# A change to a kernel

A Trainium2 kernel in raw Bass. Each change is traced through the code before it is run; then its result is given, and at the end why.

## The inputs

From the reference program:

~~~python
kernel_name = 'mk_cond_resid_d4_seqx_r4_27de65'
~~~

The reference program's inputs, by name, type and shape:

~~~text
x: float32 [8, 256, 1024]
condB_codebook: float32 [8]
itok_B_0_7: int32 [8]
itok_B_0_23: int32 [8]
itok_B_0_15: int32 [8]
L0_cond_weight: float32 [1024, 1024]
L0_cond_scale_log: float32 [1024, 8, 1]
L0_cond_lora_A: float32 [64, 1024]
L0_cond_lora_B: float32 [1024, 64]
L1_cond_W: float32 [1024, 1024]
L1_cond_Wr: float32 [8, 1024]
L1_cond_A: float32 [8, 16, 1024]
L1_cond_B: float32 [8, 1024, 16]
L2_cond_W: float32 [1024, 1024]
L2_cond_b: float32 [1024]
L2_cond_lora_As: float32 [32, 1024, 16]
L2_cond_lora_Bs: float32 [32, 16, 1024]
L3_cond_weight: float32 [16, 1024, 1024]
~~~

## The kernel

This version passes the check below. Parts that the changes do not touch are left out, as marked.

~~~python
from contextlib import ExitStack
import concourse.bass as bass
from concourse import mybir
F32 = mybir.dt.float32
F32R = mybir.dt.float32r
I32 = mybir.dt.int32
ALU = mybir.AluOpType
ACT = mybir.ActivationFunctionType
AX_X = mybir.AxisListType.X
P = 128
D = 1024
KT = D // P
NB = 8
TB = 256
TG = 512
G = NB * TB // TG
NE = 8
R1 = 16
ER = NE * R1
R0 = 64
R2 = 16
NL = 8
U0 = D
A0 = U0 + NB * R2
EC = A0 + ER + NE
EW = EC + R2 + 8
ES = EC + 8
TW = ER + NE + R2
SLOT = [7 if i == 1 else 3 + i // 2 if i % 2 else i // 2 for i in range(NB)]
TILE_AT = [A0, A0 - R2]
A_AT, WR_AT, NOW_AT = [0, R2], [ER, R2 + ER], [ER + NE, 0]
LEFT = [(0, 384), (384, 512), (896, 256)]
RIGHT = [(0, 384), (384, 512), (896, 392)]
assert sum(LEFT[2]) == A0 and sum(RIGHT[2]) == EC
CHUNK_OF = [0, 0, 0, 1, 1, 1, 1, 2]
W2_ORDER = [(2, 3, 1, 0), (0, 1, 2, 3), (0,)]
RAW = 4
WARM_UP = (8, 1, 1)
DVE_DIAG = 1
LEVELS = NL - 1
PAIRS = KT // 2
ROUNDS = LEVELS + 5
CHUNKS = ([(0, m, c) for c in range(3) for m in range(2)] + [(0, m, c) for m in range(2, KT) for c in range(3)]
          + [(1, m, c) for m in range(KT) for c in ((2, 0, 1) if m == KT - 1 else (0, 1, 2))])
N1 = 3 * KT
TILE_DONE = [max(n for n, (s, m, _) in enumerate(CHUNKS) if (s, m) == divmod(i, KT)) + 1 for i in range(2 * KT)]
HALF_K, TB2 = KT // 2, TB
E_OPS = ["A11", "S1", "S2", "S4", "S3", "A12", "A22"]
X_OPS = ["B11", "B12", "B21", "B22", "T1", "T2", "T3", "T4"]
PRODUCTS = [("A11", "B11", 0), ("S1", "T1", 2), ("S2", "T2", 0), ("S4", "B22", 2), ("S3", "T3", 0), ("A12", "B21", 4),
            ("A22", "T4", 0)]
NP = len(PRODUCTS)
BR_AFTER = {2: 1, 4: 2}
BR_BANK = [1, 4, 1]
CHUNK_BANK = [0, 2, 3, 5, 0, 2] + [(n + 3) % 6 for n in range(6, 2 * N1)]
LORA_EARLY = [0, 1, 4, 5, 2, 3, 6, 7]
LORA_AFTER = {8: 8, 9: 9, 11: 10, 12: 11, 15: 12, 16: 13, 18: 14, 19: 15}
ROUNDS_FIRST = 8
ROUNDS_IN = {2: 5, 3: 4, 4: 5, 5: 4, 6: 4, 7: 0, 8: 2, 9: 5, 10: 5, 11: 5, 12: 1}
assert ROUNDS_FIRST + sum(ROUNDS_IN.values()) == PAIRS * ROUNDS
def lora_number(u):
    return LORA_EARLY.index(u) if u in LORA_EARLY else u
def lora_bank(u):
    return LORA_EARLY.index(u) if u in LORA_EARLY else 6 + u % 2
def chunk_number(step, m, c):
    return CHUNKS.index((step, m, c))
def phase1_plan():
    beats = iter([("beat", p, r) for p in range(PAIRS) for r in range(ROUNDS)])
    def some(n):
        return [next(beats) for _ in range(n)]
    def deltas(*units):
        return [("delta", u) for u in units]
# ... lines 73 to 106 left out
def build(nc, x, cb, lang, id2, id3, w0, scale_log, lora_a, lora_bt, w1, wrt, at, bcat,
          w2t, b, las, lbs, w3t, y):
    plan = phase1_plan()
    with ExitStack() as ctx:
        def sb(name, shape, dt):
            return ctx.enter_context(nc.sbuf_tensor(name, shape, dt))
        def sem(name):
            return ctx.enter_context(nc.semaphore(name))
        with ExitStack() as whole:
            def place(name, shape):
                return whole.enter_context(nc.sbuf_tensor(name, shape, F32))
# ... lines 118 to 126 left out
        x_both = sb("x_both", [P, KT, D], F32R)
# ... lines 128 to 154 left out
        ps = ctx.enter_context(nc.psum_tensor("ps", [P, 8, 512], F32))
# ... lines 156 to 160 left out
        def lo_slot(of, i):
            return of[:, i, :].rearrange("p (k t) -> p k t", t=TB2)
        def pair_slot(of, i):
            return of[:, 2 * i:2 * i + 2, :].rearrange("p a (c t) -> p (a c) t", t=TB2)
        x_whole = {op: lo_slot(w0_w, i) for i, op in enumerate(X_OPS)}
        x_lo = {op: lo_slot(x_both, i) for i, op in enumerate(X_OPS)}
        x_hi = {"B11": lo_slot(x_pair, 0), "B12": lo_slot(x_pair, 1), "B21": pair_slot(ring_hi, 0),
                "B22": pair_slot(ring_lo, 0), "T1": pair_slot(ring_hi, 1), "T2": pair_slot(ring_lo, 1)}
        x_hi["T3"], x_hi["T4"] = x_hi["B12"], x_hi["T1"]
        def x3_block(of, at, o, j):
            return of[:, at + 1024 * (2 * o + j):at + 1024 * (2 * o + j + 1)].rearrange("p (k t) -> p k t", t=TB2)
        x3_hi = [[x3_block(mid, 0, o, j) for j in range(2)] for o in range(2)]
        x3_lo = [[x3_block(mid, 4096, o, j) for j in range(2)] for o in range(2)]
        x3_sum = [[x3_block(mid_w, 4096, o, j) for j in range(2)] for o in range(2)]
        weight = [[e_lo_w[:, 4 * k:4 * k + 4, 512 * o:512 * (o + 1)] for k in range(2)] for o in range(2)]
        slot_hi = [e_hi[:, 4 * i:4 * i + 4, 0:512] for i in range(2)]
# ... lines 177 to 180 left out
        s3_whole = tmp[:, :, :]
        e_whole = {"A11": weight[0][0], "S1": s1_whole, "S2": s2_whole, "S4": s4_whole, "S3": s3_whole,
                   "A12": weight[0][1], "A22": weight[1][1]}
        w3_ring_hi = [e_hi[:, 4 + i, 0:512] for i in range(4)]
# ... lines 185 to 194 left out
        def ring(of, i):
            return of[:, 2 * (i % 2):2 * (i % 2) + 2, :].rearrange("p a (c t) -> p (a c) t", t=P)
        def delta_of(p):
            return raw[:, 2 * (p % 2):2 * (p % 2) + 2, :].rearrange("p a (c t) -> p (a c) t", t=2 * P)
# ... lines 199 to 201 left out
        def w1_raw(m):
            return w0_w[:, 6 + m % 2, :].rearrange("p (k t) -> p k t", t=P)
        def w0_raw(m):
            return w0_w[:, m, :].rearrange("p (k t) -> p k t", t=P)
# ... lines 206 to 267 left out
        op_lo = sem("op_lo")
        prod = sem("prod")
        c_copy = sem("c_copy")
        c_sum = sem("c_sum")
# ... lines 272 to 278 left out
        bs_done = sem("bs_done")
        t_done = sem("t_done")
        gate = sem("gate")
        e_exp = sem("e_exp")
# ... lines 283 to 298 left out
        y_free = sem("y_free")
# ... lines 300 to 304 left out
        SET_END, BIAS_END = 19, 4
        HALF = [slice(0, 512), slice(512, D)]
        Y_BANKS = [[4, 0, 5, 1], [6, 2, 7, 3]]
        W3_CREDIT, BS_CREDIT = 2 * RAW, 2
        GATE_STEPS, GATE_DV = 21, 14
        def w2_piece(c, kk):
            c0, w = LEFT[c]
            return slice(2 * kk, KT if c == 2 else 2 * kk + 2), slice(c0, min(c0 + w, D))
        def w2_diagonals(c, kk):
            return [k for k in range(KT) if CHUNK_OF[k] == c and (c == 2 or k // 2 == kk) and k != DVE_DIAG]
        def w2_diag_count(c, kk):
            order = [(i, j) for i in range(3) for j in W2_ORDER[i]]
            return sum(len(w2_diagonals(*piece)) for piece in order[:order.index((c, kk)) + 1])
        def step_of(p, r, i):
            return 2 * (ROUNDS * p + r) + i + 1
        def add_of(p, level, i):
            return 2 * ((LEVELS - 1) * p + level - 1) + i + 1
        def load_w2(queue, c, kk):
            ks, cols = w2_piece(c, kk)
            queue.dma_start(e_lo_w[:, ks, cols],
                         w2t[ks.start * P:ks.stop * P, cols].rearrange("(k p) c -> p k c", p=P)
                         ).then_inc(s_w2[4 * c + kk], 16)
        def load_lora_a(queue, h):
            queue.dma_start(xraw[0:R0, 1, HALF[h]], lora_a[:, HALF[h]]).then_inc(s_lora_a[h], 16)
        @block.sync
        def _(sp):
            def load_w1(m):
                if m >= 2:
                    sp.wait_ge(ring_down, m - 1)
                sp.dma_start(w1_raw(m), w1[:, m * P:(m + 1) * P].rearrange("(k p) c -> p k c", p=P)
                             ).then_inc(s_w1[m % 2], 16)
            def load_bcat(kk):
                ks = slice(2 * kk, 2 * kk + 2)
                sp.dma_start(bcat_raw[:, ks, :], bcat[:, 2 * kk * P:2 * (kk + 1) * P].rearrange("p (k t) -> p k t", t=P)
                             ).then_inc(s_bcat[kk], 16)
            def load_w0(m):
                sp.dma_start(w0_raw(m), w0[:, m * P:(m + 1) * P].rearrange("(k p) c -> p k c", p=P)
                             ).then_inc(s_w0[m], 16)
            load_lora_a(sp, 0)
            sp.dma_start(xraw[0:R0, 0, HALF[1]], lora_bt[:, HALF[1]]).then_inc(s_lora_b[1], 16)
            for kk in W2_ORDER[0][:2]:
                load_w2(sp, 0, kk)
            load_bcat(W2_ORDER[0][0])
            sp.dma_start(w1_raw(0)[:, 0:4, :], w1[0:512, 0:P].rearrange("(k p) c -> p k c", p=P)).then_inc(s_w1[0], 16)
            load_bcat(W2_ORDER[0][1])
            for kk in W2_ORDER[0][2:]:
                load_w2(sp, 0, kk)
                load_bcat(kk)
            load_w1(1)
            for kk in range(4):
                load_w2(sp, 1, kk)
            load_lora_a(sp, 1)
            sp.dma_start(scl[:, :, :], scale_log).then_inc(s_scale, 16)
            sp.dma_start(cbt[:, 0, :], cb.rearrange("(o n) -> o n", o=1).to_broadcast([P, NL])
                         ).then_inc(s_scale, 16)
            load_w2(sp, 2, 0)
            sp.dma_start(ids_sb[0:1, 0, :], id2.rearrange("(o n) -> o n", o=1)).then_inc(s_ids, 16)
            sp.dma_start(ids_sb[0:1, 1, :], id3.rearrange("(o n) -> o n", o=1)).then_inc(s_ids, 16)
            load_w0(0)
            load_w0(1)
            sp.wait_ge(s_ids, 32)
            for i in range(NB):
                a = sp.value_load(ids_sb[0:1, 0, i:i + 1], min_val=0, max_val=las.shape[0] - 1)
                sp.dma_start(as_raw[:, SLOT[i] * P:(SLOT[i] + 1) * P],
                             las[bass.ds(a, 1)].rearrange("a p c -> p (a c)")).then_inc(s_as, 16)
            load_w1(2)
            sp.dma_start(a_raw, at.rearrange("p (k t) -> p k t", t=P)).then_inc(s_a, 16)
            load_w0(2)
            load_w0(3)
            sp.dma_start(wr_raw[:, :, :], wrt).then_inc(s_a, 16)
            sp.dma_start(lang_i[:, :], lang.rearrange("(o n) -> o n", o=1).to_broadcast([P, NB])
                         ).then_inc(s_small, 16)
            sp.dma_start(bias_col[:, :], b).then_inc(s_small, 16)
            for m in range(3, KT):
                load_w1(m)
                if m == 3:
                    sp.wait_ge(as_lo, 1)
                    load_w0(4)
                if m == 4:
                    sp.wait_ge(a_lo, 2)
                    load_w0(5)
            for m in (6, 7):
                sp.wait_ge(ring_down, m + 1)
                load_w0(m)
            def load_x(g, op):
                i = X_OPS.index(op)
                if g == 0:
                    sp.wait_ge(ring_down, KT + i + 1)
                elif op == "B12":
                    sp.wait_ge(t_done, g)
                else:
                    sp.wait_ge(prod, NP * (g - 1) + {"B11": 1, "B22": 4, "B21": 6}[op])
                k, j = divmod(i, 2)
                sp.dma_start(x_whole[op], x[g:g + 1].rearrange("g p (k t) -> p (g k) t", t=TG)
                             [:, 4 * k:4 * k + 4, TB2 * j:TB2 * (j + 1)]).then_inc(s_x[op], 16)
            def load_w3(g, j, k):
                slot = k % RAW
                a = sp.value_load(ids_sb[0:1, 1, 2 * g + j:2 * g + j + 1], min_val=0,
                                  max_val=w3t.shape[0] - 1)
                sp.wait_ge(w3_lo, 2 * (16 * g + 8 * j + k + 1))
                sp.dma_start(raw[:, slot, :], w3t[bass.ds(a, 1), k * P:(k + 1) * P, :]
                             .rearrange("a p c -> p (a c)")).then_inc(s_w3[slot], 16)
            def load_bs(g):
                for j in range(2):
                    a = sp.value_load(ids_sb[0:1, 0, 2 * g + j:2 * g + j + 1], min_val=0,
                                      max_val=lbs.shape[0] - 1)
                    sp.wait_ge(bs_done, 2 * (g + 1))
                    for c in range(3):
                        sp.dma_start(bs_raw[32 * c + R2 * j:32 * c + R2 * (j + 1), :],
                                     lbs[bass.ds(a, 1)].rearrange("a r c -> (a r) c")).then_inc(s_bs, 16)
            def group(g, last):
                for k in range(RAW):
                    load_w3(g, 0, k)
                load_bs(g)
                if not last:
                    for op in ("B11", "B12", "B22", "B21"):
                        load_x(g + 1, op)
                for k in range(RAW, KT):
                    load_w3(g, 0, k)
                for k in range(KT):
                    load_w3(g, 1, k)
            for op in X_OPS[:4]:
                load_x(0, op)
            for g in range(G):
                group(g, g == G - 1)
            sp.wait_ge(y_odd, 1)
            sp.dma_start(y[4 * G - 1:4 * G, :, 0:512].rearrange("t p c -> p (t c)"), tmp[:, 1, :]).then_inc(y_out[1], 16)
            sp.wait_ge(y_odd, 3)
            sp.dma_start(y[4 * G - 1:4 * G, :, 768:D].rearrange("t p c -> p (t c)"), tmp[:, 3, 256:512]
                         ).then_inc(y_end, 16)
        @block.gpsimd
        def _(pool):
            pool.memset(ident[:, :], 0.0).then_inc(s_ident, 1)
            pool.iota(iota_i[:, :], pattern=[[1, NE]], base=0, channel_multiplier=0).then_inc(s_iota, 1)
            pool.wait_ge(s_ident, 1)
            pool.affine_select(out=ident[:, :], in_=ident[:, :], compare_op=ALU.not_equal, fill=1.0, base=0,
                               pattern=[[-1, P]], channel_multiplier=1).then_inc(s_ident, 1)
            for j in range(2):
                pool.memset(br_now[:, j, :].bitcast(F32), 0.0).then_inc(s_ident, 1)
            pool.wait_ge(s_ident, 4)
            pool.memset(stack_al[R0:P, :].bitcast(F32), 0.0).then_inc(lora_clear, 1)
            pool.wait_ge(lora_clear, 1)
            def add_identity(d):
                return pool.tensor_tensor(d, d, ident[:, :], ALU.add)
            for item in plan:
                if item[0] == "w2":
                    _, c, kk = item
                    for k in w2_diagonals(c, kk):
                        pool.wait_ge(s_w2[4 * c + kk], 16)
                        add_identity(e_lo_w[:, k, k * P:(k + 1) * P]).then_inc(w2_diag, 1)
                elif item[0] == "w1" and item[1] > 0:
                    m = item[1]
                    pool.wait_ge(s_w1[m % 2], 16 * (m // 2 + 1))
                    add_identity(w1_raw(m)[:, m, :]).then_inc(ring_diag, 1)
                elif item[0] == "w0":
                    m = item[1]
                    pool.wait_ge(q_dve, step_of(m // 2, ROUNDS - 1, m % 2))
# ... lines 462 to 479 left out
            def w3_identity(g, j, k):
                slot = k % RAW
                d = raw[:, slot, k * P:(k + 1) * P]
                pool.wait_ge(s_w3[slot], 16 * (4 * g + 2 * j + k // RAW + 1))
                pool.tensor_tensor(d, d, ident[:, :], ALU.add).then_inc(w3_diag, 1)
            def group(g, last):
                for j in range(2):
                    for k in range(KT):
                        w3_identity(g, j, k)
                        if j == 0 and k == 5 and not last:
                            now(g + 1, False)
            pool.wait_ge(br_down, 3)
            pool.wait_ge(e2_down, 4)
            now(0, True)
            pool.wait_ge(q_dve, step_of(PAIRS - 1, ROUNDS - 1, 1))
            pool.memset(h2_tok[:, :, :], 0.0).then_inc(h2_clear, 1)
# ... lines 496 to 498 left out
        def _(act):
            act.dma_start(xraw[0:R0, 0, HALF[0]], lora_bt[:, HALF[0]]).then_inc(s_lora_b[0], 16)
            act.dma_start(w1_raw(0)[:, 4:KT, :], w1[512:D, 0:P].rearrange("(k p) c -> p k c", p=P)).then_inc(s_w1_first, 16)
            def delta(u):
                p, q = divmod(u, 4)
                act.wait_ge(delta_mm, lora_number(u) + 1)
                if p >= 2:
                    act.wait_ge(q_dve, step_of(p - 2, ROUNDS - 1, 1))
                act.activation(delta_of(p)[:, 2 * q:2 * q + 2, :],
                               ps[:, lora_bank(u), :].rearrange("p (k t) -> p k t", t=2 * P), ACT.Copy,
                               scale=0.5).then_inc(delta_out, 1)
            def split_w2(c, kk):
                ks, cols = w2_piece(c, kk)
                act.wait_ge(s_w2[4 * c + kk], 16)
                if w2_diagonals(c, kk):
                    act.wait_ge(w2_diag, w2_diag_count(c, kk))
                if (c, kk) == (0, DVE_DIAG // 2):
                    act.wait_ge(w2_diag_dve, 1)
                act.activation(e_hi[:, ks, cols], e_lo_w[:, ks, cols], ACT.Copy).then_inc(w2_hi, 1)
            def split_ring(i, whole):
                if i == 0:
                    act.wait_ge(first_diag, 1)
                else:
                    act.wait_ge(ring_diag, i)
                if i >= 2:
                    act.wait_ge(chunk_mm, TILE_DONE[i - 2])
                ks = slice(0, KT if i else 4)
                act.activation(ring(ring_hi, i)[:, ks, :], whole[:, ks, :], ACT.Copy).then_inc(ring_up, 1)
            def beat(p, r):
                level = r - 2
                if 1 <= level < LEVELS:
                    for i in range(2):
                        act.wait_ge(q_dve, step_of(p, r - 1, i))
                        act.activation(acc[i], acc[i], ACT.Identity,
                                       bias=dif[:, LEVELS - 1 - level:LEVELS - level]).then_inc(q_add, 1)
            def evac(n):
                step, m, c = CHUNKS[n]
                c0, w = (LEFT, RIGHT)[step][c]
                act.wait_ge(chunk_mm, n + 1)
                act.activation((e_mid_w, e_lo_w)[step][:, m, c0:c0 + w], ps[:, CHUNK_BANK[n], 0:w],
                               ACT.Copy).then_inc(chunk_out, 1)
            def split_x(g, op):
                i = X_OPS.index(op)
                if i < 4:
                    if g:
                        act.wait_ge(prod, NP * g)
                    elif i >= 2:
                        act.wait_ge(chunk_mm, TILE_DONE[2 * KT - 2])
                    act.wait_ge(s_x[op], 16 * (g + 1))
                else:
                    act.wait_ge(t_add, 4 * g + {"T1": 1, "T3": 2, "T2": 3, "T4": 4}[op])
                    if op == "T3":
                        act.wait_ge(t_done, g + 1)
                    elif op == "T4":
                        act.wait_ge(prod, NP * g + 2)
                    elif g == 0:
                        act.wait_ge(chunk_mm, 2 * N1)
                act.activation(x_hi[op], x_whole[op], ACT.Copy).then_inc(x_hi_done, 1)
            def split_weight(g, op):
                i = E_OPS.index(op)
                if op in ("S1", "S2", "S4", "S3"):
                    act.wait_ge(e_add, 4 * g + {"S1": 1, "S2": 2, "S4": 3, "S3": 4}[op])
                if i >= 2:
                    act.wait_ge(prod, NP * g + i - 1)
                elif i == 0 and g:
                    act.wait_ge(prod, NP * g)
                elif i == 0:
                    act.wait_ge(chunk_mm, 2 * N1)
                for h in range(2):
                    act.activation(slot_hi[i % 2][:, 2 * h:2 * h + 2, :], e_whole[op][:, 2 * h:2 * h + 2, :], ACT.Copy
                                   ).then_inc(op_hi, 1)
            for item in plan:
# ... lines 571 to 614 left out
                    if item[1:] == (0, 3):
                        act.wait_ge(s_set, SET_END)
                    beat(*item[1:])
                elif what == "f":
                    evac(item[1])
                elif what == "e1":
                    _, c, kk = item
                    c0, w = RIGHT[c]
                    ks, cols = slice(2 * kk, 2 * kk + 2), slice(c0, min(c0 + w, A0))
                    act.wait_ge(chunk_mm, chunk_number(0, KT - 1, c) + 1)
                    act.wait_ge(chunk_out, chunk_number(0, KT - 1, c) + 1 if kk == 3 else TILE_DONE[KT - 2])
                    act.activation(e_hi[:, ks, cols], e_mid_w[:, ks, cols], ACT.Copy).then_inc(e1_up, 1)
                elif what == "e2":
                    kk = item[1]
                    ks, cols = slice(2 * kk, 2 * kk + 2), slice(U0, EC)
                    act.wait_ge(chunk_mm, chunk_number(1, KT - 1, 2) + 1)
                    act.wait_ge(chunk_out, chunk_number(1, KT - 1, 2) + 1 if kk == 3 else TILE_DONE[2 * KT - 2])
                    act.activation(e_hi[:, ks, cols], e_lo_w[:, ks, cols], ACT.Copy).then_inc(e2_up, 1)
                elif what == "x":
                    split_x(0, X_OPS[item[1]])
                elif what == "a11":
                    split_weight(0, "A11")
            def split_w3(g, j, k):
                act.wait_ge(w3_diag, 16 * g + 8 * j + k + 1)
                n = 2 * g + j
                for h in range(2):
                    old = 2 * k + h - 4
                    if old >= 0:
                        act.wait_ge(ring_free, (2 * KT - 2) * n + old + 1)
                    elif j == 0:
                        act.wait_ge(prod, NP * g + 6)
                    elif old < -2:
                        act.wait_ge(ring_free, (2 * KT - 2) * n + old + 3)
                    else:
                        act.wait_ge(y_mm, 4 * (n - 1) + 2 * (old + 3))
                    act.activation(w3_ring_hi[(2 * k + h) % 4], raw[:, k % RAW, h * 512:(h + 1) * 512],
                                   ACT.Copy).then_inc(w3_hi, 1)
            def y_evac(g, j, i):
                n = 8 * g + 4 * j + i
                h, t = divmod(i, 2)
                act.wait_ge(y_mm, n + 1)
                if n >= 4:
                    act.wait_ge(y_out[i], 16 * (2 * g + j))
                act.activation(tmp[:, i, :], ps[:, Y_BANKS[j][2 * t + h], :], ACT.Copy).then_inc(y_free, 1)
                act.wait_ge(y_free, n + 1)
                act.dma_start(y[4 * g + 2 * j + t:4 * g + 2 * j + t + 1, :, h * 512:(h + 1) * 512]
                              .rearrange("t p c -> p (t c)"), tmp[:, i, :]).then_inc(y_out[i], 16)
            def y_last(i):
                h, t = divmod(i, 2)
                act.wait_ge(y_mm, 8 * G - 4 + i + 1)
                act.wait_ge(y_out[i], 16 * (2 * G - 1))
                act.activation(tmp[:, i, :], ps[:, Y_BANKS[1][2 * t + h], :], ACT.Copy).then_inc(y_even, 1)
                act.wait_ge(y_even, h + 1)
                act.dma_start(y[4 * G - 2 + t:4 * G - 1 + t, :, h * 512:(h + 1) * 512]
                              .rearrange("t p c -> p (t c)"), tmp[:, i, :]).then_inc(y_out[i], 16)
            def keep(bank, to, at):
                for m in range(4):
                    ins = act.activation(to[:, m, :], ps[:, bank + m // 2, TB2 * (m % 2):TB2 * (m % 2 + 1)], ACT.Identity,
                                         bias=bias_col[:, at + m:at + m + 1])
                ins.then_inc(c_copy, 1)
            def split_x3(o, j):
                act.activation(x3_hi[o][j], x3_sum[o][j], ACT.Copy).then_inc(x3_hi_done, 1)
            def group(g, last):
                split_weight(g, "S1")
                act.wait_ge(t_done, g + 1)
                act.activation(tok, ps[:, 4:8, TW:2 * TW], ACT.Copy).then_inc(part_done, 1)
                split_x(g, "T3")
                split_weight(g, "S2")
                act.wait_ge(prod, NP * g + 1)
                keep(0, x3_sum[0][0], 0)
                act.wait_ge(s_bs, 96 * (g + 1))
                for h in range(2):
                    act.activation(bs_half[h], bs_raw[:, h * 512:(h + 1) * 512], ACT.Copy).then_inc(bs_hi1, 1)
                split_weight(g, "S4")
                act.wait_ge(prod, NP * g + 2)
                keep(2, x3_sum[1][1], 4)
                split_x(g, "T4")
                split_weight(g, "S3")
                act.wait_ge(prod, NP * g + 3)
                keep(0, x3_sum[0][1], 0)
                act.wait_ge(tok_done, g + 1)
                act.wait_ge(h2_clear, 1)
                for j in range(2):
                    act.activation(h2_tok[:, 2 * j:2 * j + 2, R2 * j:R2 * (j + 1)],
                                   tok[:, 2 * j:2 * j + 2, NOW_AT[j]:NOW_AT[j] + R2], ACT.Copy).then_inc(h2_tok_done, 1)
                act.wait_ge(gate, GATE_STEPS * g + GATE_DV)
                act.activation(gw[:, 1, :], gw[:, 0, :], ACT.Exp).then_inc(e_exp, 1)
                split_weight(g, "A12")
                split_weight(g, "A22")
                act.wait_ge(gt_mm, g + 1)
                act.activation(gt_hi, ps[:, 7, :], ACT.Copy).then_inc(gt_hi_done, 1)
                for t in range(4):
                    act.activation(h2_sum[:, t * P:(t + 1) * P], ps[32 * t:32 * (t + 1), 6, 0:P], ACT.Copy, scale=2.0
                                   ).then_inc(h2_turned, 1)
                act.wait_ge(h2_summed, 2 * (g + 1))
                for i in range(2):
                    act.activation(h2_k[32 * i:32 * (i + 1), :], h2_sum, ACT.Copy).then_inc(h2_hi_done, 1)
                split_w3(g, 0, 0)
                split_w3(g, 0, 1)
                act.wait_ge(c_sum, 4 * g + 2)
                split_x3(0, 0)
                act.wait_ge(gate_mm, 4 * g + 2)
                keep(0, x3_sum[1][0], 4)
                act.wait_ge(c_copy, 4 * g + 4)
                split_x3(1, 0)
                act.wait_ge(c_sum, 4 * g + 3)
                split_x3(0, 1)
                act.wait_ge(c_sum, 4 * g + 4)
                split_x3(1, 1)
                for k in range(2, KT):
                    split_w3(g, 0, k)
                    if k >= 4 and not last:
                        split_x(g + 1, X_OPS[k - 4])
                split_w3(g, 1, 0)
                for k in range(1, KT):
                    split_w3(g, 1, k)
                    if k <= 4:
                        y_evac(g, 0, k - 1)
                    elif k == 5 and not last:
                        split_x(g + 1, "T1")
                    elif k == 6 and not last:
                        split_x(g + 1, "T2")
                if not last:
                    split_weight(g + 1, "A11")
                for i in range(4):
                    if not last:
                        y_evac(g, 1, i)
                    elif i % 2 == 0:
                        y_last(i)
            act.wait_ge(s_small, 32)
            for g in range(G):
                group(g, g == G - 1)
            act.wait_ge(y_odd, 2)
            act.dma_start(y[4 * G - 1:4 * G, :, 512:768].rearrange("t p c -> p (t c)"), tmp[:, 3, 0:256]
# ... lines 749 to 753 left out
        def _(dve):
            steps = [0]
            def link(ins):
                steps[0] += 1
                ins.then_inc(s_set, 1)
                dve.wait_ge(s_set, steps[0])
            def minus(out, whole, hi):
                return dve.tensor_tensor(out, whole, hi.bitcast(F32), ALU.subtract)
# ... lines 762 to 773 left out
                def s(i):
                    return thr[:, i:i + 1]
                def tt(i):
                    return cbt[:, 3, i:i + 1]
# ... lines 778 to 788 left out
            def language_bias():
                dve.wait_ge(s_iota, 1)
                dve.wait_ge(s_small, 32)
                dve.tensor_copy(iota_f[:, :], iota_i[:, :]).then_inc(s_bias, 1)
                dve.tensor_copy(lang_f[:, :], lang_i[:, :]).then_inc(s_bias, 1)
                dve.wait_ge(s_bias, 2)
                dve.tensor_tensor(lbias[:, :, :], iota_f[:, :].unsqueeze(1).to_broadcast([P, NB, NE]),
                                  lang_f[:, :].unsqueeze(2).to_broadcast([P, NB, NE]), ALU.is_equal).then_inc(s_bias, 1)
                dve.wait_ge(s_bias, 3)
                dve.tensor_scalar(lbias[:, :, :], lbias[:, :, :], 5.0, None, ALU.mult).then_inc(s_bias, 1)
            def split_ring(i, whole):
                dve.wait_ge(ring_up, i + 1)
                ks = slice(0, KT if i else 4)
                minus(ring(ring_lo, i)[:, ks, :], whole[:, ks, :], ring(ring_hi, i)[:, ks, :]).then_inc(ring_down, 1)
# ... lines 803 to 836 left out
            def add_x(g):
                if g:
                    dve.wait_ge(prod, NP * g)
                else:
                    dve.wait_ge(ring_down, 2 * KT)
                dve.wait_ge(s_x["B11"], 16 * (g + 1))
                dve.wait_ge(s_x["B12"], 16 * (g + 1))
                dve.tensor_tensor(x_whole["T1"], x_whole["B12"], x_whole["B11"], ALU.subtract).then_inc(t_add, 1)
                dve.wait_ge(s_x["B22"], 16 * (g + 1))
                dve.tensor_tensor(x_whole["T3"], x_whole["B22"], x_whole["B12"], ALU.subtract).then_inc(t_add, 1)
            def add_x_more(g):
                dve.wait_ge(t_add, 4 * g + 1)
                dve.tensor_tensor(x_whole["T2"], x_whole["B22"], x_whole["T1"], ALU.subtract).then_inc(t_add, 1)
                dve.wait_ge(s_x["B21"], 16 * (g + 1))
                dve.wait_ge(t_add, 4 * g + 3)
                dve.tensor_tensor(x_whole["T4"], x_whole["B21"], x_whole["T2"], ALU.subtract).then_inc(t_add, 1)
            def split_x(g, op):
                dve.wait_ge(x_hi_done, 8 * g + X_OPS.index(op) + 1)
                dve.wait_ge(t_add, 4 * g + 4)
                minus(x_lo[op], x_whole[op], x_hi[op]).then_inc(x_lo_done, 1)
            def split_weight(g, op):
                i = E_OPS.index(op)
                for h in range(2):
                    ks = slice(2 * h, 2 * h + 2)
                    dve.wait_ge(op_hi, 2 * NP * g + 2 * i + h + 1)
                    minus(slot_lo[i % 2][:, ks, :], e_whole[op][:, ks, :], slot_hi[i % 2][:, ks, :]).then_inc(op_lo, 1)
            n_w2 = n_e1 = n_e2 = 0
            for item in plan:
# ... lines 865 to 947 left out
                elif what == "a11":
                    split_weight(0, "A11")
            dve.wait_ge(chunk_out, 2 * N1)
            dve.sem_inc(bs_done, BS_CREDIT)
            def split_w3(g, j, k):
                for h in range(2):
                    n = 32 * g + 16 * j + 2 * k + h
                    dve.wait_ge(w3_hi, n + 1)
                    s4 = (2 * k + h) % 4
                    minus(w3_ring_lo[s4], raw[:, k % RAW, h * 512:(h + 1) * 512], w3_ring_hi[s4]).then_inc(w3_lo, 1)
            def gating(g):
                n = [0]
                def step(ins):
                    n[0] += 1
                    ins.then_inc(gate, 1)
                    dve.wait_ge(gate, GATE_STEPS * g + n[0])
                dve.wait_ge(part_done, g + 1)
                dve.tensor_tensor(tok, ps[:, 4:8, 0:TW], tok, ALU.add).then_inc(tok_done, 1)
                dve.wait_ge(tok_done, g + 1)
                for j in range(2):
                    bias = lbias[:, 2 * g + j:2 * g + j + 1, :].to_broadcast([P, 2, NE])
                    step(dve.tensor_tensor(lg[:, 2 * j:2 * j + 2, :],
                                           tok[:, 2 * j:2 * j + 2, WR_AT[j]:WR_AT[j] + NE], bias, ALU.add))
                io = iota_f[:, :].unsqueeze(1).to_broadcast([P, 4, NE])
                for i in range(2):
                    if i == 1:
                        step(dve.scalar_tensor_tensor(out=lg[:, :, :], in0=oh[:, 0, :, :], scalar=-3.0e38,
                                                      in1=lg[:, :, :], op0=ALU.mult, op1=ALU.add))
                    step(dve.tensor_reduce(mx[:, i, :], lg[:, :, :], AX_X, ALU.max))
                    step(dve.tensor_tensor(oh[:, 2, :, :], lg[:, :, :],
                                           mx[:, i, :].unsqueeze(2).to_broadcast([P, 4, NE]), ALU.is_equal))
                    step(dve.scalar_tensor_tensor(out=oh[:, 2, :, :], in0=oh[:, 2, :, :], scalar=-float(NE),
                                                  in1=io, op0=ALU.mult, op1=ALU.add))
                    step(dve.tensor_reduce(mx[:, 2 + i, :], oh[:, 2, :, :], AX_X, ALU.min))
                    step(dve.tensor_tensor(oh[:, i, :, :], oh[:, 2, :, :],
                                           mx[:, 2 + i, :].unsqueeze(2).to_broadcast([P, 4, NE]), ALU.is_equal))
                step(dve.tensor_tensor(gw[:, 0, :], mx[:, 1, :], mx[:, 0, :], ALU.subtract))
                assert n[0] == GATE_DV
                split_weight(g, "S3")
                dve.wait_ge(e_exp, g + 1)
                step(dve.tensor_scalar(gw[:, 2, :], gw[:, 1, :], 1.0, None, ALU.add))
                step(dve.reciprocal(gw[:, 3, :], gw[:, 2, :]))
                step(dve.tensor_scalar(gw[:, 4, :], gw[:, 3, :], 2.0, None, ALU.mult))
                step(dve.tensor_tensor(gw[:, 5, :], gw[:, 4, :], gw[:, 1, :], ALU.mult))
                for i in range(2):
                    step(dve.tensor_tensor(oh[:, i, :, :], oh[:, i, :, :],
                                           gw[:, 4 + i, :].unsqueeze(2).to_broadcast([P, 4, NE]), ALU.mult))
                step(dve.tensor_tensor(oh[:, 2, :, :], oh[:, 0, :, :], oh[:, 1, :, :], ALU.add))
                for j in range(2):
                    for t in range(2):
                        part = tok[:, 2 * j + t, A_AT[j]:A_AT[j] + ER].rearrange("p (e r) -> p e r", e=NE)
                        step_ins = dve.tensor_tensor(
                            part, part, oh[:, 2, 2 * j + t, :].unsqueeze(2).to_broadcast([P, NE, R1]), ALU.mult)
                        step_ins.then_inc(g_done, 1)
                assert n[0] == GATE_STEPS, n[0]
            def sum_block(bank, with_, to):
                return dve.tensor_tensor(to.rearrange("p (a k) t -> p a (k t)", a=2), ps[:, bank:bank + 2, :],
                                         with_.rearrange("p (a k) t -> p a (k t)", a=2), ALU.add).then_inc(c_sum, 1)
            def split_x3(g, n, o, j):
                dve.wait_ge(x3_hi_done, 4 * g + n + 1)
                minus(x3_lo[o][j], x3_sum[o][j], x3_hi[o][j]).then_inc(x3_done, 1)
            def group(g, last):
                if g:
                    dve.wait_ge(y_mm, 8 * g)
                dve.tensor_tensor(s1_whole, weight[1][0], weight[1][1], ALU.add).then_inc(e_add, 1)
                dve.wait_ge(e_add, 4 * g + 1)
                dve.tensor_tensor(s2_whole, s1_whole, weight[0][0], ALU.subtract).then_inc(e_add, 1)
                dve.wait_ge(e_add, 4 * g + 2)
                split_weight(g, "S1")
                dve.tensor_tensor(s4_whole, weight[0][1], s2_whole, ALU.subtract).then_inc(e_add, 1)
                split_x(g, "T3")
                split_weight(g, "S2")
                if g:
                    for i in range(4):
                        dve.wait_ge(y_out[i], 16 * 2 * g)
                dve.tensor_tensor(s3_whole, weight[0][0], weight[1][0], ALU.subtract).then_inc(e_add, 1)
                split_weight(g, "S4")
                gating(g)
                split_weight(g, "A12")
                for h in range(2):
                    dve.wait_ge(bs_hi1, 2 * g + h + 1)
                    v = bs_half[h][32:64, :]
                    minus(v, bs_raw[32:64, h * 512:(h + 1) * 512], v).then_inc(bs_done, 1)
                split_x(g, "T4")
                dve.wait_ge(prod, NP * g + 5)
                dve.wait_ge(c_copy, 4 * g + 2)
                sum_block(0, x3_sum[1][1], x3_sum[1][1])
                dve.wait_ge(gt_hi_done, g + 1)
                minus(gt_lo, ps[:, 7, :], gt_hi).then_inc(gt_done, 1)
                split_weight(g, "A22")
                dve.wait_ge(h2t_mm, g + 1)
                dve.wait_ge(h2_turned, 4 * (g + 1))
                for i in range(2):
                    dve.scalar_tensor_tensor(out=h2_sum, in0=ps[32 * i:32 * (i + 1), 6, :], scalar=2.0, in1=h2_sum,
                                             op0=ALU.mult, op1=ALU.add).then_inc(h2_summed, 1)
                    dve.wait_ge(h2_summed, 2 * g + i + 1)
                dve.wait_ge(h2_hi_done, 2 * (g + 1))
                minus(h2_k[64:96, :], h2_sum, h2_k[0:32, :]).then_inc(h2_done, 1)
                split_w3(g, 0, 0)
                split_w3(g, 0, 1)
                dve.wait_ge(gate_mm, 4 * g + 1)
                dve.wait_ge(c_copy, 4 * g + 1)
                sum_block(4, x3_sum[0][0], x3_sum[0][0])
                split_x3(g, 0, 0, 0)
                dve.wait_ge(gate_mm, 4 * g + 3)
                dve.wait_ge(c_copy, 4 * g + 3)
                sum_block(2, x3_sum[0][1], x3_sum[0][1])
                split_x3(g, 1, 1, 0)
                dve.wait_ge(gate_mm, 4 * g + 4)
                dve.wait_ge(c_sum, 4 * g + 1)
                sum_block(6, x3_sum[1][1], x3_sum[1][1])
                split_x3(g, 2, 0, 1)
                split_x3(g, 3, 1, 1)
                for k in range(2, KT):
                    split_w3(g, 0, k)
                    if k == 3 and not last:
                        add_x(g + 1)
                    elif k == 5 and not last:
                        add_x_more(g + 1)
                for k in range(KT):
                    split_w3(g, 1, k)
                    if k < 4 and not last:
                        split_x(g + 1, X_OPS[k])
                    elif 5 <= k < 7 and not last:
                        split_x(g + 1, X_OPS[k - 1])
                if not last:
                    split_weight(g + 1, "A11")
                if last:
                    for i in (1, 3):
                        dve.wait_ge(y_mm, 8 * G - 4 + i + 1)
                        dve.wait_ge(y_out[i], 16 * (2 * G - 1))
                        if i == 1:
                            dve.tensor_copy(tmp[:, i, :], ps[:, Y_BANKS[1][2], :]).then_inc(y_odd, 1)
                        else:
                            dve.tensor_copy(tmp[:, i, 0:256], ps[:, Y_BANKS[1][3], 0:256]).then_inc(y_odd, 1)
                            dve.wait_ge(y_mm, 8 * G + 1)
# ... lines 1084 to 1087 left out
        def _(pe):
            def product(out, a, b_, start, stop, **kw):
                pe.matmul(out, a[0], b_[0], start=start, stop=False, **kw)
                pe.matmul(out, a[0], b_[1], start=False, stop=False, **kw)
                return pe.matmul(out, a[1], b_[0], start=False, stop=stop, **kw)
            def lora_pass(u, low):
                p, q = divmod(u, 4)
                a_cols = slice(2 * P * p, 2 * P * (p + 1))
                for i in range(2):
                    b_cols = slice((2 * q + i) * P, (2 * q + i + 1) * P)
                    ins = pe.matmul(ps[:, lora_bank(u), 2 * P * i:2 * P * (i + 1)], stack_b[:, b_cols],
                                    (stack_a, stack_al)[low][:, a_cols], start=not low and i == 0, stop=bool(low),
                                    skip_group_check=True)
                if low:
                    ins.then_inc(delta_mm, 1)
            def lora(u):
                if u >= len(LORA_EARLY):
                    pe.wait_ge(delta_out, u - 1)
                for low in range(2):
                    lora_pass(u, low)
            def wait_left(c, k):
                if c == 2 and k == 0:
                    pe.wait_ge(w2_lo, 9)
                    pe.wait_ge(as_lo, 1)
                elif c == 1 and k % 2 == 0:
                    pe.wait_ge(w2_lo, 4 + W2_ORDER[1].index(k // 2) + 1)
            def br_product(c, k, start, stop):
                c0, w = LEFT[c]
                return product(ps[:, BR_BANK[c], 0:w], (bcat_up[:, k, :], bcat_down[:, k, :]),
                               (e_hi[:, k, c0:c0 + w], e_lo[:, k, c0:c0 + w]), start, stop)
            def br(c):
                if c < 2:
                    pe.wait_ge(delta_out, BR_BANK[c] + 1)
                if c == 2:
                    pe.wait_ge(br_down, 1)
                for k in range(KT):
                    ins = br_product(c, k, k == 0, k == KT - 1)
                ins.then_inc(br_mm, 1)
# ... lines 1126 to 1169 left out
            def warm_up(n):
                for _ in range(n):
                    pe.matmul(ps[:, 7, 0:P], ident[:, :], ident[:, :], start=True, stop=True)
            pe.wait_ge(s_ident, 4)
            warm_up(WARM_UP[0])
# ... lines 1175 to 1191 left out
            for n in range(1, 2 * N1):
# ... lines 1193 to 1195 left out
                if n in LORA_AFTER:
# ... lines 1197 to 1199 left out
                    lora(LORA_AFTER[n])
            def low_rank(g):
                pe.wait_ge(x_lo_done, 8 * g + 4)
                pe.wait_ge(now_ready, 6 * (g + 1))
                if g == 0:
                    pe.wait_ge(e2_down, 4)
                    pe.wait_ge(chunk_out, 2 * N1 - 3)
                for t in range(4):
                    if g:
                        pe.wait_ge(y_free, 8 * (g - 1) + (2, 2, 5, 6)[t])
                    ecols = slice(TILE_AT[t // 2], TILE_AT[t // 2] + TW)
                    cols = slice((t % 2) * P, (t % 2 + 1) * P)
                    for k in range(KT):
                        block = f"B{k // 4 + 1}{t // 2 + 1}"
                        pe.matmul(ps[:, 4 + t, 0:TW], x_lo[block][:, k % 4, cols], e_hi[:, k, ecols],
                                  start=k == 0, stop=False, skip_group_check=True)
                        ins = pe.matmul(ps[:, 4 + t, 0:2 * TW].rearrange("p (h c) -> p h c", h=2),
                                        x_hi[block][:, k % 4, cols], e_both[:, k, :, ecols],
                                        start=False, stop=k == KT - 1, skip_group_check=True)
                ins.then_inc(t_done, 1)
            def tile_of(bank, m):
                return ps[:, bank + m // 2, TB2 * (m % 2):TB2 * (m % 2 + 1)]
            def block_product(g, i, start):
                e, xs, bank = PRODUCTS[i]
                s = i % 2
                pe.wait_ge(x_lo_done, 8 * g + max(4, X_OPS.index(xs) + 1))
                for k in range(4):
                    if k % 2 == 0:
                        pe.wait_ge(op_lo, 2 * NP * g + 2 * i + k // 2 + 1)
                    for m in range(4):
                        cols = slice(m * P, (m + 1) * P)
                        ins = product(tile_of(bank, m), (slot_hi[s][:, k, cols], slot_lo[s][:, k, cols]),
                                      (x_hi[xs][:, k, :], x_lo[xs][:, k, :]), start and k == 0 and m % 2 == 0, k == 3,
                                      skip_group_check=True)
                ins.then_inc(prod, 1)
            def gates(g, o, j, bank, start):
                ts = slice(TB2 * j, TB2 * (j + 1))
                for m in range(4):
                    cols = slice((4 * o + m) * P, (4 * o + m + 1) * P)
                    product(tile_of(bank, m), (br_hi[:, cols], br_lo[:, cols]), (gt_hi[:, ts], gt_lo[:, ts]),
                            start and m % 2 == 0, False, skip_group_check=True)
                    ins = pe.matmul(tile_of(bank, m), bs_half[o][:, m * P:(m + 1) * P], h2_k[:, ts],
                                    start=False, stop=True, skip_group_check=True)
                ins.then_inc(gate_mm, 1)
            def turn_h2(g):
                pe.wait_ge(h2_tok_done, 2 * (g + 1))
                pe.matmul(ps[:, 6, 0:P], h2_tok.rearrange("p t c -> p (t c)"), ident[:, :],
                          start=True, stop=True, is_transpose=True, skip_group_check=True)
            def turn_g(g):
                pe.wait_ge(g_done, 4 * (g + 1))
                for t in range(4):
                    at = A_AT[t // 2]
                    ins = pe.transpose(ps[:, 7, t * P:(t + 1) * P], tok[:, t, at:at + ER], ident[:, :])
                ins.then_inc(gt_mm, 1)
            def h2_add(g):
                pe.wait_ge(gt_done, g + 1)
                pe.wait_ge(h2_turned, 4 * (g + 1))
                for j in range(2):
                    cols = slice(2 * j * P, 2 * (j + 1) * P)
                    pe.matmul(ps[0:64, 6, cols], br_now[:, j, :], gt_hi[:, cols], start=j == 0, stop=False,
                              skip_group_check=True)
                    ins = pe.matmul(ps[0:32, 6, cols], br_now[:, j, 0:2 * R2], gt_lo[:, cols], start=False, stop=True,
                                    skip_group_check=True)
                ins.then_inc(h2t_mm, 1)
            def y_product(g, j, last=False):
                banks = Y_BANKS[j]
                for k in range(KT):
                    if k % 4 == 0:
                        pe.wait_ge(x3_done, 4 * g + 2 * j + k // 4 + 1)
                    for h in range(2):
                        pe.wait_ge(w3_lo, W3_CREDIT + 32 * g + 16 * j + 2 * k + h + 1)
                        s4 = (2 * k + h) % 4
                        if k == 0 and j == 0:
                            if h == 0:
                                pe.wait_ge(c_sum, 4 * g + 2)
                            else:
                                pe.wait_ge(c_copy, 4 * g + 4)
                        elif k == 0:
                            pe.wait_ge(c_sum, 4 * g + 4 - h)
                        for t in range(2):
                            cols = slice(t * P, (t + 1) * P)
                            a = (x3_hi[k // 4][j][:, k % 4, cols], x3_lo[k // 4][j][:, k % 4, cols])
                            if last and (h, t) == (1, 1):
                                for i, half in enumerate((slice(0, 256), slice(256, 512))):
                                    if i == 1 and k == 0:
                                        pe.wait_ge(y_free, 8 * (G - 1) + 1)
                                    ins = product(ps[:, (banks[3], Y_BANKS[0][0])[i], 0:256], a,
                                                  (w3_ring_hi[s4][:, half], w3_ring_lo[s4][:, half]), k == 0, k == KT - 1,
                                                  skip_group_check=True)
                                    if k == KT - 1:
                                        ins.then_inc(y_mm, 1)
                                continue
                            ins = product(ps[:, banks[2 * t + h], :], a, (w3_ring_hi[s4], w3_ring_lo[s4]),
                                          k == 0, k == KT - 1, skip_group_check=True)
                            if k == KT - 1:
                                ins.then_inc(y_mm, 1)
                        if k < KT - 1:
                            ins.then_inc(ring_free, 1)
            def group(g, last=False):
                low_rank(g)
                if g:
                    pe.wait_ge(y_free, 8 * (g - 1) + 4)
                else:
                    pe.wait_ge(chunk_out, 2 * N1 - 1)
                block_product(g, 0, True)
                if g:
                    pe.wait_ge(y_free, 8 * g)
                else:
                    pe.wait_ge(chunk_out, 2 * N1)
                block_product(g, 1, True)
                pe.wait_ge(c_copy, 4 * g + 1)
                block_product(g, 2, False)
                pe.wait_ge(c_copy, 4 * g + 2)
                block_product(g, 3, False)
                pe.wait_ge(c_copy, 4 * g + 3)
                block_product(g, 4, False)
                turn_h2(g)
                turn_g(g)
                block_product(g, 5, True)
                h2_add(g)
                pe.wait_ge(c_sum, 4 * g + 1)
                block_product(g, 6, False)
                pe.wait_ge(h2_done, g + 1)
                pe.wait_ge(bs_done, BS_CREDIT + 2 * (g + 1))
                gates(g, 0, 0, 4, False)
                gates(g, 1, 0, 0, False)
                gates(g, 0, 1, 2, False)
                gates(g, 1, 1, 6, True)
                y_product(g, 0)
                y_product(g, 1, last)
            for g in range(G):
                group(g, g == G - 1)
def kernel(**inputs):
    import numpy as np
    import concourse.bacc as bacc
    from concourse import mybir as mb
    from concourse.bass_utils import run_bass_kernel_spmd
    a = {k: np.asarray(v) for k, v in inputs.items()}
    arrays = {
        "x_t": a["x"].reshape(G, TG, KT, P).transpose(0, 3, 2, 1).reshape(G, P, KT * TG),
        "codebook": a["condB_codebook"],
        "language": a["itok_B_0_7"],
        "adapter2": a["itok_B_0_23"],
        "adapter3": a["itok_B_0_15"],
        "w0": a["L0_cond_weight"],
        "scale_log": a["L0_cond_scale_log"].reshape(KT, P, NE).transpose(1, 0, 2),
        "lora_a": a["L0_cond_lora_A"],
        "lora_b_t": a["L0_cond_lora_B"].T,
        "w1": a["L1_cond_W"],
        "wr_t": a["L1_cond_Wr"].T.reshape(KT, P, NE).transpose(1, 0, 2),
        "a_t": a["L1_cond_A"].reshape(ER, KT, P).transpose(2, 1, 0).reshape(P, KT * ER),
        "b_cat": a["L1_cond_B"].transpose(1, 0, 2).reshape(KT, P, ER).transpose(1, 0, 2).reshape(P, KT * ER),
        "w2_t": a["L2_cond_W"].T,
        "bias2": a["L2_cond_b"].reshape(KT, P).T,
        "as2": a["L2_cond_lora_As"].reshape(-1, KT, P, R2).transpose(0, 2, 1, 3).reshape(-1, P, KT * R2),
        "bs2": a["L2_cond_lora_Bs"],
        "w3_t": a["L3_cond_weight"].transpose(0, 2, 1),
    }
    arrays = {k: np.ascontiguousarray(v) for k, v in arrays.items()}
    nc = bacc.Bacc("TRN2", target_bir_lowering=False, num_devices=1, dynamic_dma_scratch_size=512)
    aps = [nc.dram_tensor(k, v.shape, mb.dt.from_np(v.dtype), kind="ExternalInput").ap()
           for k, v in arrays.items()]
    y = nc.dram_tensor("y", (NB * TB // P, P, D), mb.dt.float32, kind="ExternalOutput").ap()
    build(nc, *aps, y)
    r = run_bass_kernel_spmd(nc, [arrays], core_ids=[0])
    return r.results[0]["y"].reshape(NB, TB, D)
~~~

## The check

Each version is built for the chip and then run in the instruction-level simulator with its race detector on. The run must end, and the outputs must be finite and agree with the reference within bounds. A version can fail by a data race, a semaphore race, a deadlock, NaN or inf, wrong values, a read of memory that it has not written, or a refusal by the build. The simulator fills memory that was never written with NaN and refuses most reads of bytes that still belong to an earlier tile.

## Change 1, to the kernel above

~~~diff
--- before.py
+++ after.py
@@ -676,12 +676,12 @@
                 act.activation(x3_hi[o][j], x3_sum[o][j], ACT.Copy).then_inc(x3_hi_done, 1)
             def group(g, last):
                 split_weight(g, "S1")
+                split_weight(g, "S2")
+                act.wait_ge(prod, NP * g + 1)
+                keep(0, x3_sum[0][0], 0)
                 act.wait_ge(t_done, g + 1)
                 act.activation(tok, ps[:, 4:8, TW:2 * TW], ACT.Copy).then_inc(part_done, 1)
                 split_x(g, "T3")
-                split_weight(g, "S2")
-                act.wait_ge(prod, NP * g + 1)
-                keep(0, x3_sum[0][0], 0)
                 act.wait_ge(s_bs, 96 * (g + 1))
                 for h in range(2):
                     act.activation(bs_half[h], bs_raw[:, h * 512:(h + 1) * 512], ACT.Copy).then_inc(bs_hi1, 1)
@@ -1015,8 +1015,8 @@
                 dve.wait_ge(e_add, 4 * g + 2)
                 split_weight(g, "S1")
                 dve.tensor_tensor(s4_whole, weight[0][1], s2_whole, ALU.subtract).then_inc(e_add, 1)
+                split_weight(g, "S2")
                 split_x(g, "T3")
-                split_weight(g, "S2")
                 if g:
                     for i in range(4):
                         dve.wait_ge(y_out[i], 16 * 2 * g)
@@ -1296,12 +1296,14 @@
                         if k < KT - 1:
                             ins.then_inc(ring_free, 1)
             def group(g, last=False):
-                low_rank(g)
                 if g:
                     pe.wait_ge(y_free, 8 * (g - 1) + 4)
+                    block_product(g, 0, True)
+                    low_rank(g)
                 else:
+                    low_rank(g)
                     pe.wait_ge(chunk_out, 2 * N1 - 1)
-                block_product(g, 0, True)
+                    block_product(g, 0, True)
                 if g:
                     pe.wait_ge(y_free, 8 * g)
                 else:
~~~

### Trace

1. Hunks in order.
- ACT `group`: `split_weight(g,"S2")`, the wait `prod >= 7g+1` and `keep(0, ...)` move ahead of the `t_done` wait, the `tok` copy and `split_x(g,"T3")`. Touched: slot_hi[0], x3_sum[0][0], PSUM banks 0-1 and 4-7, op_hi, c_copy, part_done, x_hi_done.
- DVE `group`: S2 split before T3 split. Touched: slot_lo[0], x_lo["T3"], op_lo, x_lo_done.
- PE `group`: for g>=1, `block_product(g,0,True)` runs before `low_rank(g)`; for g=0 the order stays. Touched: banks 0-1 and 4-7, prod, t_done.

2. Does product 0 have its inputs without the waits of low_rank? It uses ("A11","B11",0). It waits `x_lo_done >= 8g+max(4,1)` = 8g+4, the same value that low_rank asks for. It also waits op_lo 14g+1 and 14g+2, the two A11 halves. `now_ready` covers columns from TILE_AT, which product 0 does not read. For g=1 the values are 12, 15 and 16, all posted at the tail of group 0.

3. Are banks 0-1 free? The y evacuation takes `Y_BANKS[j][2*t+h]`: for j=0, i=0..3 gives banks 4, 5, 0, 1; for j=1 it gives 6, 7, 2, 3. `y_free >= 8(g-1)+4` therefore covers 4, 5, 0 and 1. At g=1 that is 4, at g=3 it is 20. Low_rank then waits +2, +2, +5, +6 for banks 4, 5, 6, 7, and product 1 waits 8g for banks 2-3. All match.

4. The event prod = 7g+1 no longer implies that low_rank(g) has ended for g>=1. Its consumers are therefore listed.
- `load_x(g+1,"B11")` waits that value and overwrites x_whole["B11"]. Low_rank reads only x_lo, x_hi, e_hi and e_both, never x_whole. The DVE readers of the old B11 precede x_lo_done 8g+4 through `t_add 4g+4`. B12 waits t_done itself.
- ACT split S2 writes `e_hi[:, 0:4, 0:512]`. Low_rank reads columns from 1136 to 1304, so these are disjoint. The definition of slot_lo is left out.
- keep(0) reads banks 0-1 while PE writes banks 4-7. By the Trainium skill's PSUM page a collision needs the same bank and quadrant, so none arises. It writes x3_sum[0][0] in mid_w; the printed low_rank operands name no mid tensor, though the placement lines are left out. The earlier PE reads of that block, in y_product(g-1), precede prod 7g+1.

5. Can x_hi or x_lo be overwritten under the later low_rank? x_hi["T3"] is x_hi["B12"], and ACT T3 still waits `t_done >= g+1`. x_hi["T4"] is x_hi["T1"], waits prod 7g+2, and is not a low_rank operand. B11, B21 and B22 of the next group wait prod 7(g+1). These closures hold for g=0, 1 and 3.

6. Cycle check, g=1. The ACT tail of group 0 does A11 and y_evac up to y_free 8. Then S1 waits e_add 5 (DVE, after y_mm 8), and S2 waits prod 8. PE product 0 needs y_free 4 and op_lo 16, none behind S2. Then keep(0), and t_done 2 needs low_rank with now_ready 12, posted from Pool in group 0. The body of `now` is left out, but its call follows w3_identity(0,5), whose load needs w3_lo work that DVE reaches only after gating(0). PE product 1 needs S1 and x_lo_done 13; T1 was split in group 0. Product 2 needs S2 and c_copy 5. No loop appears.

7. DVE order: the S2 wait is op_hi 14g+5 and +6, posted by ACT before its T3. The T3 wait is x_hi_done 8g+7. ACT emits in the same new order. S4 on ACT waits e_add 4g+3, and DVE adds s4 before both splits. Product 4 needs x_lo_done 8g+7, and x_lo_done order stays T3 then T4. For g=0, prod 1 follows low_rank(0), and t_done 1 is already met.

8. Does a later tok copy expose banks 4-7? Product 5 writes bank 4 only after `turn_g` waits g_done 4(g+1), which follows part_done through gating. turn_h2 on bank 6 waits h2_tok_done, behind `tok_done`. Previous tok readers finished before t_done. The copy stays ordered.

9. Accumulation: product 0 starts banks 0-1, and low_rank starts only banks 4-7. A start clears written bits in its own bank, so product 2 still adds onto product 0. Each moved semaphore has the same single incrementing engine and the same counts.

10. Weighing: no fault follows from printed lines. The riskiest new overlap is low_rank(g) beside the S2 split and keep(0); disjoint e_hi columns, separate banks and T3's `act.wait_ge(t_done, g + 1)` close it. Unseen aliases of slot_lo and mid_w leave a small risk. The forecast is a pass.

Verdict before the run: it passes the check (chance of passing: 88 in 100).

### Result

The version failed with a data race.

~~~text
RaceCondition: Single-core race (core 0)
WRITE(w0_w) without proper synchronization with prior op READ(x_both) which is PE instruction #2012, but this WRITE is only synchronized with PE instructions through #2011. The current op is SDMA packets on HWDGE queue of SP (qSPDynamicHW) engines 0,1,2,3,4,5,6,7,8,9,10,11,12,13,14,15 (#88 on engine 0).
Prior Instruction I-6476 :  PE Matmult wait:S[y_free]>=2 out=[dt.float32@ps_set+2048:[[4096, 128], [1, 152]]] in=[dt.float32r@e_both_set+1152:[[20992, 128], [1, 152]], dt.float32r@x_both_set:[[8192, 128], [1, 128]]] start_tensor_calc=True stop_tensor_calc=False tile_size=(128, 128) tile_position=(0, 0) 
Current Instruction I-634 :  SP DMACopy wait:S[prod]>=8 out=[dt.float32@w0_w_set:[[8192, 128], [256, 4], [1, 256]]] in=[dt.float32@x_t_set+1048576:[[4096, 128], [512, 4], [1, 256]]] queue=qSPDynamicHW mode=Copy oob_is_err=True cce_op=AluOpType.bypass single_packet=False ant_dge_precooked=True  update:S[s_x_B11]+=16
~~~

## Trying a fix

The write is `load_x(2, "B11")`: its source starts at 1048576, two groups of 524288 elements, and it waits `prod` 8. The read, PE #2012, waits `y_free` 2 and takes column 1152 of e_both with x_both at offset 0, so it is the first matmul of `low_rank(1)`, on `x_lo["B11"]`. The message sets w0_w against x_both, so `x_whole["B11"]` and `x_lo["B11"]` share bytes, which step 4 denied. Product 0 ends at #2011 and posts 8; the change put `low_rank(g)` behind it. The B11 load must also wait for `t_done` g. Its `prod` wait has to stay, because in group 0 `low_rank` still precedes product 0. B12 already waits `t_done`; B22 and B21 wait for `prod` counts posted after low_rank.

~~~diff
--- before.py
+++ after.py
@@ -394,4 +394,6 @@
                     sp.wait_ge(t_done, g)
                 else:
+                    if op == "B11":
+                        sp.wait_ge(t_done, g)
                     sp.wait_ge(prod, NP * (g - 1) + {"B11": 1, "B22": 4, "B21": 6}[op])
                 k, j = divmod(i, 2)
~~~

For B11 the two waits together cover product 0 and all of low_rank, in either order. No new loop should arise: the next load on SP, B12, already waits for the same `t_done` count, and low_rank needs nothing from the B11 load behind it. No count changes. What remains is a second overlap hidden by this one, through left-out placements of slot_lo, mid_w or tok, or the left-out body of `now`; that risk looks small. Chance of passing: 88 in 100.

The patched version passed the check.

The pass confirms that B11's missing wait was the reported fault and that none of the left-out placements hid a second one that the check meets; the patched version was not run on a chip. The patch cures the fault and keeps every moved line. It gives up only the overlap of the B11 load with `low_rank(g)`, which the kernel before the change did not have either. The printed code shows no other place to mend.

## Why change 1 failed

A load that overwrites bytes that other engines read needs a wait that covers every one of those reads, under whatever name the bytes are read. The rule comes from the code and the message. Before the change `low_rank(g)` came ahead of `block_product(g, 0, True)`, and matmuls complete in program order (the Trainium skill's TensorE page), so the `prod` count covered both. A chip is exposed too, since nothing holds the DMA back and raw data of the next group could replace low parts still being read. That corruption was not run.

The trace in hindsight. Step 4 picked the right load and the right semaphore value, then closed with "Low_rank reads only x_lo, x_hi, e_hi and e_both, never x_whole". That assumed that different Python names mean different bytes.

The printed code pointed the other way, though the line that places `w0_w` is left out, so before the run the sharing was likely rather than shown. The `whole` scope is opened before `x_both = sb(...)` and has evidently closed by then, and both dictionaries use `lo_slot` with the same index.

The load waits gave the same hint. `{"B11": 1, "B22": 4, "B21": 6}` are the counts after the last block products that read those operands through `x_lo` and `x_hi`. The printed PE code never reads `x_whole`, so a load into it has reason to wait for those products if the storage is shared.

Step 5 asked whether x_hi or x_lo could be overwritten. It checked the ACT writers, and for B11, B21 and B22 gave only "wait prod 7(g+1)", leaving out the SP loads into the aliased bytes, so its closing "These closures hold" is false for x_lo["B11"]. Step 10 then said that no fault follows from the printed lines, took the overlap of low_rank(g) with the S2 split and keep(0) for the riskiest one, and named slot_lo and mid_w as the alias risk; it missed `x_both` and the B11 load.

To carry over. When reads move behind the instruction that posts a semaphore count, check every write that rests on that count, directly or through other waits, against the bytes of those operands, following aliases through allocation scopes rather than comparing names.
